# A change to a kernel

A Trainium2 kernel in raw Bass. Each change is traced through the code before it is run; then its result is given, and at the end why.

## The inputs

From the reference program:

~~~python
kernel_name = 'mk_dlrm_tower_d1_rec_r8_d7e81d'
~~~

The reference program's inputs, by name, type and shape:

~~~text
dense_ctx: float32 [512, 16]
ids: int32 [512, 32]
tbl_0: float32 [1000, 256]
tbl_1: float32 [1000, 256]
tbl_2: float32 [1250, 256]
tbl_3: float32 [12500, 256]
tbl_4: float32 [1000, 256]
tbl_5: float32 [1000, 256]
tbl_6: float32 [1000, 256]
tbl_7: float32 [1000, 256]
tbl_8: float32 [1250, 256]
tbl_9: float32 [1250, 256]
tbl_10: float32 [12500, 256]
tbl_11: float32 [1250, 256]
tbl_12: float32 [1000, 256]
tbl_13: float32 [1000, 256]
tbl_14: float32 [12500, 256]
tbl_15: float32 [12500, 256]
tbl_16: float32 [1000, 256]
tbl_17: float32 [12500, 256]
tbl_18: float32 [12500, 256]
tbl_19: float32 [1000, 256]
tbl_20: float32 [1250, 256]
tbl_21: float32 [12500, 256]
tbl_22: float32 [1250, 256]
tbl_23: float32 [12500, 256]
tbl_24: float32 [1250, 256]
tbl_25: float32 [1000, 256]
tbl_26: float32 [1000, 256]
tbl_27: float32 [1250, 256]
tbl_28: float32 [1250, 256]
tbl_29: float32 [1000, 256]
tbl_30: float32 [1250, 256]
tbl_31: float32 [1250, 256]
W_top1: float32 [512, 512]
b_top1: float32 [512]
W_top2: float32 [512, 256]
b_top2: float32 [256]
W_top3: float32 [256, 1]
~~~

## The kernel

This version passes the check below. Lines that stand in the diff are not repeated here, as marked.

~~~python
from contextlib import ExitStack
import concourse.bass as bass
from concourse import mybir
F32 = mybir.dt.float32
F32R = mybir.dt.float32r
I32 = mybir.dt.int32
ALU = mybir.AluOpType
# ... lines 8 to 13 stand in the diff
        bases.append(at)
        at += r
    return bases
def dlrm_tower(nc, ids, row_base, tables, ids_small, small_tables, small_rows, spread, dense_t, identity,
               w1_pairs, w1_dense, b1, w2, b2, w3, out):
    FPG, SMALL = P // QUAD, ids_small.shape[0]
    GROUPS, GPF = ids.shape[1], ids.shape[2]
    F = FPG * GPF + SMALL
    D = tables.shape[1]
    BATCH = ids_small.shape[1]
    JJ, H1 = w1_pairs.shape[1], w1_pairs.shape[2]
    H2 = w2.shape[1]
    ND = dense_t.shape[0]
    CHUNKS = BATCH // P
    GPC = GROUPS // CHUNKS
    KD = D // P
    N1, N2 = H1 // P, H2 // P
    VP, VC = small_rows.shape
    VE = VP // 16 * 16
    SKEW = F + 1
    HALF = F // 2
    K1 = F * HALF // P
# ... lines 36 to 57 stand in the diff
        def psum(name, shape):
            return ctx.enter_context(nc.psum_tensor(name, shape, F32))
        def sem(name):
            return ctx.enter_context(nc.semaphore(name))
# ... lines 62 to 81 stand in the diff
        packed = sb("packed", [P, K1, P])
        w1_sb = sb("w1_sb", [P, K1, H1])
        b1_sb = sb("b1_sb", [P, N1])
        w2_sb = sb("w2_sb", [P, N1, H2])
        b2_sb = sb("b2_sb", [P, N2])
        w3_sb = sb("w3_sb", [P, N2])
        h1 = sb("h1", [P, N1, P])
        h2 = sb("h2", [P, N2, P])
        y = sb("y", [1, BATCH])
        turned = psum("turned", [P, BANKS, KD, 2 * P])
        gram = psum("gram", [P, 2, QPG, TPQ, P])
        p1 = psum("p1", [P, N1, P])
# ... lines 94 to 103 stand in the diff
        dense_ready = sem("dense_ready")
        weights_in = sem("weights_in")
        bias_in = sem("bias_in")
        warm_ready = sem("warm_ready")
        idx_ready = sem("idx_ready")
# ... lines 109 to 117 stand in the diff
        quads_multiplied = sem("quads_multiplied")
        sums_act = sem("sums_act")
        sums_dve = sem("sums_dve")
        flip_done = sem("flip_done")
        both_ready = sem("both_ready")
        pack_done = sem("pack_done")
        packed_act = sem("packed_act")
        packed_dve = sem("packed_dve")
        p1_done = sem("p1_done")
        h1_ready = sem("h1_ready")
        h1_dve = sem("h1_dve")
        p2_done = sem("p2_done")
        h2_ready = sem("h2_ready")
        h2_dve = sem("h2_dve")
        p3_done = sem("p3_done")
# ... lines 133 to 148 stand in the diff
            t0 = (g % GPC * QPG + q) * TPQ
# ... lines 150 to 157 stand in the diff
        def packed_block(c, k):
            return both[:, c, k * P:(k + 1) * P]
        def last_pack(k):
            return (p1[:, k, :], turned[:, 0, 0, (k % 2) * P:(k % 2 + 1) * P])[k // 2]
        def last_p1(n):
            return gram[:, n // 2, n % 2, 0, :]
        def last_p2(n):
            return turned[:, 1 + n, 0, 0:P]
        last_p3 = p1[0:1, 0, :]
        def pair_runs():
            runs = []
            for x in range(JJ):
                for lo in range(0, x + HALF + 1, JJ):
                    first, last = max(lo, x + 1), min(lo + JJ - 1, x + HALF)
                    if first > last:
                        continue
                    at = HALF * x + first - x - 1
                    straight = min((F - 1 - lo) // JJ + 1, K1)
                    runs.append((0, straight, at, (lo // JJ * QUAD + x) * JJ + first % JJ, last - first + 1))
                    if straight < K1:
                        wrapped = lo + straight * JJ - F
                        row = (wrapped // JJ * QUAD + x + straight * JJ + 1) * JJ + first % JJ
                        count = K1 - straight
                        if x + (K1 - 1) * JJ == F - 1:
                            count -= 1
                        if count:
                            runs.append((straight, count, at, row, last - first + 1))
            return runs
        w1_rows = w1_pairs.rearrange("p j n -> (p j) n")
        RUNS = pair_runs()
        W1_DMAS, WEIGHT_DMAS = len(RUNS), len(RUNS) + 2
        def ordered(x):
            return x.rearrange("p (t n) -> p n t", n=FPG)
# ... lines 191 to 203 stand in the diff
            for k0, ks, at, row, run in RUNS:
                src = w1_rows[row:row + run, :]
                sp.dma_start(w1_sb[at:at + run, k0:k0 + ks, :],
                             bass.AP(src.tensor, src.offset, [[H1, run], [(QUAD + JJ) * JJ * H1, ks], [1, H1]])
                             ).then_inc(weights_in, 16)
            sp.dma_start(w1_sb[P - ND:, K1 - 1, :], w1_dense).then_inc(weights_in, 16)
            sp.dma_start(w2_sb[:, :, :], w2.rearrange("(k p) n -> p k n", p=P)).then_inc(weights_in, 16)
            sp.dma_start(b1_sb[:, :], b1).then_inc(bias_in, 16)
            sp.dma_start(b2_sb[:, :], b2).then_inc(bias_in, 16)
            sp.dma_start(w3_sb[:, :], w3).then_inc(bias_in, 16)
            sp.wait_ge(y_ready, CHUNKS)
            sp.dma_start(out, y[:, :]).then_inc(out_done, 16)
# ... lines 216 to 234 stand in the diff
                    pe.wait_ge(small_split, piece + 1)
# ... lines 236 to 264 stand in the diff
                for q in range(QPG):
                    for t in range(TPQ):
# ... lines 267 to 273 stand in the diff
            def pack(c):
                pe.wait_ge(both_ready, c + 1)
                pe.wait_ge(dense_ready, 1)
                if c:
                    pe.wait_ge(y_ready, c)
                for k in range(K1):
                    last = nc.tensor.transpose(p1[:, k, :], packed_block(c, k), ident[:, :])
                last.then_inc(pack_done, 1)
            def first_layer(c):
                pe.wait_ge(packed_act, c + 1)
                pe.wait_ge(weights_in, 16 * WEIGHT_DMAS)
                for n in range(N1):
                    for k in range(K1):
                        last = nc.tensor.matmul(p1[:, n, :], w1_sb[:, k, n * P:(n + 1) * P], packed[:, k, :],
                                                start=(k == 0), stop=(k == K1 - 1))
                last.then_inc(p1_done, 1)
            def second_layer(c):
                pe.wait_ge(h1_ready, c + 1)
                for n in range(N2):
                    for k in range(N1):
                        last = nc.tensor.matmul(p1[:, n, :], w2_sb[:, k, n * P:(n + 1) * P], h1[:, k, :],
                                                start=(k == 0), stop=(k == N1 - 1))
                last.then_inc(p2_done, 1)
            def third_layer(c):
                pe.wait_ge(h2_ready, c + 1)
                for k in range(N2):
                    last = nc.tensor.matmul(p1[0:1, 2, :], w3_sb[:, k:k + 1], h2[:, k, :],
                                            start=(k == 0), stop=(k == N2 - 1))
                last.then_inc(p3_done, 1)
# ... lines 303 to 330 stand in the diff
                if g and not late:
                    multiply(g - 1)
                    if done >= 0 and g % GPC == 1:
# ... lines 334 to 340 stand in the diff
            for _ in range(FILLERS):
                nc.tensor.matmul(turned[:, 1, 0, :], warm[:, 0:P], warm[:, :], start=True, stop=True)
            c = CHUNKS - 1
            pe.wait_ge(y_ready, c)
            for k in range(K1):
                if k % 2 == 0:
                    pe.wait_ge(both_ready, c + 1 + k // 2)
                last = nc.tensor.transpose(last_pack(k), packed_block(c, k), ident[:, :])
                if k % 2:
                    last.then_inc(pack_done, 1)
            for k in range(K1):
                pe.wait_ge((packed_act, packed_dve)[k // 2], (c + 1, 1)[k // 2])
                for n in range(N1):
                    last = nc.tensor.matmul(last_p1(n), w1_sb[:, k, n * P:(n + 1) * P], packed[:, k, :],
                                            start=(k == 0), stop=(k == K1 - 1))
                    if k == K1 - 1:
                        last.then_inc(p1_done, 1)
            for k in range(N1):
                pe.wait_ge((h1_ready, h1_dve)[k % 2], (c + k // 2 + 1, k // 2 + 1)[k % 2])
                for n in range(N2):
                    last = nc.tensor.matmul(last_p2(n), w2_sb[:, k, n * P:(n + 1) * P], h1[:, k, :],
                                            start=(k == 0), stop=(k == N1 - 1))
                    if k == N1 - 1:
                        last.then_inc(p2_done, 1)
            for k in range(N2):
                pe.wait_ge((h2_ready, h2_dve)[k], (c + 1, 1)[k])
                last = nc.tensor.matmul(last_p3, w3_sb[:, k:k + 1], h2[:, k, :], start=(k == 0), stop=(k == N2 - 1))
            last.then_inc(p3_done, 1)
        @block.scalar
        def _(act):
            def copy(dst, src):
                return nc.scalar.activation(dst, src, ACT.Copy)
            def round_small_table(k):
                for v in range(VC):
                    piece = k * VC + v
                    if v % (VC // LOADS[k]) == 0:
                        act.wait_ge(small_in[k][v * LOADS[k] // VC], 16)
                    if v == 0:
                        act.wait_ge(small_rest_in[k], 16)
# ... lines 380 to 404 stand in the diff
                    act.wait_ge(flip_done, g // GPC - 1)
                copy(quad_sums(g, 0), products(g, 0)).then_inc(sums_act, 1)
            def copy_packed(c):
                act.wait_ge(pack_done, c + 1)
                if c:
                    act.wait_ge(p1_done, c)
                copy(packed[:, :, :], p1[:, :, :]).then_inc(packed_act, 1)
            def finish_h1(c):
                act.wait_ge(p1_done, c + 1)
                act.wait_ge(bias_in, 16 * BIAS_DMAS)
                if c:
                    act.wait_ge(p2_done, c)
                for n in range(N1):
                    last = nc.scalar.activation(h1[:, n, :], p1[:, n, :], ACT.Relu, bias=b1_sb[:, n:n + 1])
                last.then_inc(h1_ready, 1)
            def finish_h2(c):
                act.wait_ge(p2_done, c + 1)
                if c:
                    act.wait_ge(p3_done, c)
                for n in range(N2):
                    last = nc.scalar.activation(h2[:, n, :], p1[:, n, :], ACT.Relu, bias=b2_sb[:, n:n + 1])
                last.then_inc(h2_ready, 1)
            def finish_y(c):
                act.wait_ge(p3_done, c + 1)
# ... lines 429 to 457 stand in the diff
                    copy_products(g - 1)
                    if done >= 0 and g % GPC == 1:
                        copy_packed(done)
                        finish_h1(done)
                    if done >= 0 and g % GPC == 2:
                        finish_h2(done)
            copy_products(GROUPS - 1)
            c = CHUNKS - 1
            act.wait_ge(pack_done, c + 1)
            act.wait_ge(p1_done, c)
            copy(packed[:, 0:K1 // 2, :], p1[:, 0:K1 // 2, :]).then_inc(packed_act, 1)
            act.wait_ge(p2_done, c)
            for n in range(0, N1, 2):
                act.wait_ge(p1_done, c + n + 1)
                nc.scalar.activation(h1[:, n, :], last_p1(n), ACT.Relu, bias=b1_sb[:, n:n + 1]).then_inc(h1_ready, 1)
            act.wait_ge(p2_done, c + 1)
            act.wait_ge(p3_done, c)
            nc.scalar.activation(h2[:, 0, :], last_p2(0), ACT.Relu, bias=b2_sb[:, 0:1]).then_inc(h2_ready, 1)
# ... lines 476 to 502 stand in the diff
                    dve.wait_ge(flip_done, g // GPC - 1)
                nc.vector.tensor_copy(quad_sums(g, 1), products(g, 1)).then_inc(sums_dve, 1)
            def flip(c, j0, j1):
                dve.wait_ge(sums_act, (c + 1) * GPC)
                dve.wait_ge(sums_dve, (c + 1) * GPC)
                if c:
                    dve.wait_ge(both_ready, c)
                nc.vector.transpose(flipped[:, j0 * F:j1 * F].rearrange("p (j i) -> p j i", i=F),
                                    sums[:, c % 2, j0:j1, :]).then_inc(flip_done, 1)
            def flip_chunk(c):
                flip(c, 0, F)
# ... lines 514 to 540 stand in the diff
            c = CHUNKS - 1
            flip(c, 0, FIRST_ROWS)
            dve.wait_ge(flip_done, c + 1)
            nc.vector.tensor_copy(pairs_out(c, 0, HALF), pairs(0, HALF)).then_inc(both_ready, 1)
            flip(c, FIRST_ROWS, F)
            dve.wait_ge(flip_done, c + 2)
            nc.vector.tensor_copy(pairs_out(c, HALF, F - 1), pairs(HALF, F - 1)).then_inc(both_ready, 1)
            dve.wait_ge(pack_done, c + 2)
            dve.wait_ge(p1_done, c)
            nc.vector.tensor_copy(packed[:, K1 // 2:, :], turned[:, 0, 0, :].rearrange("p (k b) -> p k b", b=P)
                                  ).then_inc(packed_dve, 1)
            dve.wait_ge(bias_in, 16 * BIAS_DMAS)
            dve.wait_ge(p2_done, c)
            for n in range(1, N1, 2):
                dve.wait_ge(p1_done, c + n + 1)
                nc.vector.tensor_scalar(h1[:, n, :], last_p1(n), b1_sb[:, n:n + 1], 0.0, ALU.add,
                                        ALU.max).then_inc(h1_dve, 1)
            dve.wait_ge(p2_done, c + 2)
            nc.vector.tensor_scalar(h2[:, 1, :], last_p2(1), b2_sb[:, 1:2], 0.0, ALU.add,
                                    ALU.max).then_inc(h2_dve, 1)
            dve.wait_ge(p3_done, c + 1)
            nc.vector.tensor_copy(ordered(y[:, c * P:]), last_p3.rearrange("p (n t) -> p n t", n=FPG)
                                  ).then_inc(y_ready, 1)
def kernel(**inputs):
    import numpy as np
    import concourse.bacc as bacc
    from concourse.bass_utils import run_bass_kernel_spmd
    n_small, pieces = 4, 8
    ids = np.asarray(inputs["ids"])
    batch, fields = ids.shape
    tables = [np.asarray(inputs[f"tbl_{f}"]) for f in range(fields)]
    w1, w2, w3 = (np.asarray(inputs[f"W_top{n}"]) for n in (1, 2, 3))
    n_pairs = fields * (fields - 1) // 2
    by_size = sorted(range(fields), key=lambda f: len(tables[f]))
    small = sorted(by_size[:n_small])
    gathered = [f for f in range(fields) if f not in small]
    at = np.array(gathered + small)
    v = len(tables[small[0]])
    assert all(len(tables[f]) == v for f in small) and v % pieces == 0 and v // pieces <= P
    per_gather = P // QUAD
    ids_gathered = ids[:, gathered].reshape(batch // QUAD, QUAD, -1, per_gather).transpose(3, 1, 0, 2)
    base = np.array(table_bases([len(tables[f]) for f in gathered]), np.float32)
    i, j = np.meshgrid(at, at, indexing="ij")
    a, b = np.minimum(i, j), np.maximum(i, j)
    row = np.where(i == j, n_pairs, a * fields - a * (a + 1) // 2 + b - a - 1)
    padded = np.concatenate([w1[:n_pairs], np.zeros((1, w1.shape[1]), w1.dtype)])
    order = row.reshape(fields, P // QUAD, -1).transpose(1, 0, 2).reshape(P, -1)
    arrays = {
        "ids": np.ascontiguousarray(ids_gathered.reshape(P, batch // QUAD, -1)),
        "row_base": np.repeat(base.reshape(-1, per_gather).T, QUAD, axis=0),
        "tables": np.concatenate([tables[f] for f in gathered]),
        "ids_small": np.ascontiguousarray(ids[:, small].T),
        "small_tables": np.stack([tables[f] for f in small]).reshape(n_small, v // pieces, pieces, -1),
        "small_rows": np.arange(v, dtype=np.float32).reshape(-1, pieces),
        "spread": np.repeat(np.eye(n_small, dtype=np.float32)[:, :, None], v // pieces, axis=2),
        "dense_t": np.ascontiguousarray(np.asarray(inputs["dense_ctx"]).T),
        "identity": np.eye(P, dtype=np.float32),
        "w1_pairs": padded[order],
        "w1_dense": w1[n_pairs:],
        "b1": np.ascontiguousarray(np.asarray(inputs["b_top1"]).reshape(-1, P).T),
        "w2": w2,
        "b2": np.ascontiguousarray(np.asarray(inputs["b_top2"]).reshape(-1, P).T),
        "w3": np.ascontiguousarray(w3[:, 0].reshape(-1, P).T),
    }
    nc = bacc.Bacc("TRN2", target_bir_lowering=False, num_devices=1)
    args = [nc.dram_tensor(name, a.shape, mybir.dt.from_np(a.dtype), kind="ExternalInput").ap()
            for name, a in arrays.items()]
    out = nc.dram_tensor("out", (1, batch), F32, kind="ExternalOutput").ap()
    dlrm_tower(nc, *args, out)
    result = run_bass_kernel_spmd(nc, [arrays], core_ids=[0]).results[0]["out"]
    return result.reshape(-1, 1)
~~~

## The check

Each version is built for the chip and then run in the instruction-level simulator with its race detector on. The run must end, and the outputs must be finite and agree with the reference within bounds. A version can fail by a data race, a semaphore race, a deadlock, NaN or inf, wrong values, a read of memory that it has not written, or a refusal by the build. The simulator fills memory that was never written with NaN and refuses most reads of bytes that still belong to an earlier tile.

## Change 1, to the kernel above

~~~diff
--- before.py
+++ after.py
@@ -8,6 +8,9 @@
 ACT = mybir.ActivationFunctionType
 P = 128
 QUAD = 32
+GATHERED_ROWS = (1250, 12500, 1000, 1000, 1250, 1250, 12500, 1250, 1000, 1000, 12500, 12500, 1000, 12500,
+                 12500, 1000, 1250, 12500, 1250, 12500, 1250, 1000, 1000, 1250, 1250, 1000, 1250, 1250)
+EXTRA = (2, 3)
 def table_bases(rows):
     bases, at = [], 0
     for r in rows:
@@ -36,22 +39,27 @@
     TPQ = 4
     QPG = 2
     TPC = P // FPG
-    UNITS = [tuple(range(j, min(j + 2, GPF))) for j in range(0, GPF, 2)]
-    UPG = len(UNITS)
+    LOOKUPS = SMALL + len(EXTRA)
+    HP = P // 2
+    PAIRS = GROUPS // 2
+    GPP = 2 * GPF - 1
+    SHARED = GPF - 1
+    EVEN, ODD = (0, 1, 2, 3), (4, 5, 6)
+    UNITS = ((0, 1), (2, 3), (4, 5), (SHARED,), (7, 8), (9, 10), (11, 12))
+    UPP = len(UNITS)
     BANKS = 3
-    ACT_UNITS, DVE_UNITS = (0, 2), (1, 3)
-    ACT_PARTS, DVE_PARTS = len(ACT_UNITS) + 1, len(DVE_UNITS)
-    ROW_GROUPS = 6
-    LOADS = (4, 2, 2, 2)
+    ROW_PAIRS = 4
+    LOADS = (4,) + (2,) * (LOOKUPS - 1)
     HOT_SLOTS = 5
     LOOKUP_LAG = 3
     WARM_UP = 30
-    FILLERS = 16
+    FILLERS = 8
     FIRST_ROWS = HALF + 1
-    LATE = 2 * GPC
+    LATE = 3 * GPC - 1
     BIAS_DMAS = 3
     assert D == 2 * P and F == QUAD and H1 == 4 * P and ND == HALF
-    assert UPG == 4 and QUAD == QPG * TPQ * FPG
+    assert QUAD == QPG * TPQ * FPG and GPF == 7 and len(GATHERED_ROWS) == FPG * GPF
+    assert sum(GATHERED_ROWS) == tables.shape[0] and all(GATHERED_ROWS[f] == VP * VC for f in EXTRA)
     with ExitStack() as ctx:
         def sb(name, shape, dt=F32):
             return ctx.enter_context(nc.sbuf_tensor(name, shape, dt))
@@ -62,20 +70,31 @@
         ids_sb = sb("ids_sb", [P, GROUPS, GPF], I32)
         base_sb = sb("base_sb", [P, GPF])
         idx = sb("idx", [P, GROUPS, GPF], I32)
-        ids_all = sb("ids_all", [P, SMALL, BATCH], I32)
+        ids_odd = sb("ids_odd", [P, GROUPS, GPF], I32)
+        base_odd = sb("base_odd", [P, GPF])
+        idx_shared = sb("idx_shared", [P, PAIRS], I32)
+        ids_few = sb("ids_few", [SMALL, BATCH], I32)
+        ids_few_f = sb("ids_few_f", [SMALL, BATCH])
+        spread_sb = sb("spread_sb", [SMALL, SMALL, VP])
+        lanes = sb("lanes", [P, QUAD])
+        ids_lanes = sb("ids_lanes", [P, GROUPS, QUAD])
+        ones = sb("ones", [P, VP])
+        ids_all = sb("ids_all", [VP, LOOKUPS, BATCH])
         small_rows_sb = sb("small_rows_sb", [VP, VC])
-        small_sb = sb("small_sb", [VP, SMALL, VC, D])
+        front = sb("front", [P, LOOKUPS * VC * D])
+        small_sb = front[0:VP, :].rearrange("p (k v d) -> p k v d", v=VC, d=D)
         warm = sb("warm", [P, 2 * P], F32R)
         warm_out = sb("warm_out", [P, 1])
         small_hi = sb("small_hi", [VP, HOT_SLOTS, D], F32R)
         small_lo = sb("small_lo", [VP, HOT_SLOTS, D], F32R)
         one_hot = sb("one_hot", [VP, HOT_SLOTS, BATCH], F32R)
-        looked_up = sb("looked_up", [P, KD, BATCH, SMALL])
+        looked_up = sb("looked_up", [P, GROUPS, KD, QUAD, LOOKUPS])
         ident = sb("ident", [P, P])
-        rows = sb("rows", [P, ROW_GROUPS, GPF, D])
-        e = sb("e", [P, 2, KD, QUAD * F])
-        sums = sb("sums", [P, 2, F, TPC])
-        flipped = sb("flipped", [P, F * F])
+        rows = sb("rows", [P, ROW_PAIRS, GPP, D])
+        e = front[:, 0:4 * KD * QUAD * F].rearrange("p (r k s x) -> p r k s x", r=2, s=2, k=KD)
+        sums_at, flipped_at = 4 * KD * QUAD * F, 4 * KD * QUAD * F + 2 * F * TPC
+        sums = front[:, sums_at:flipped_at].rearrange("p (c j t) -> p c j t", c=2, t=TPC)
+        flipped = front[:, flipped_at:flipped_at + F * F]
         both = sb("both", [P, CHUNKS, F * HALF])
         dense_sb = sb("dense_sb", [ND, BATCH])
         dense_turn = sb("dense_turn", [ND, CHUNKS, P])
@@ -94,10 +113,18 @@
         ids_in = sem("ids_in")
         base_in = sem("base_in")
         rows_in = sem("rows_in")
-        small_ids_in = [sem(f"small_ids_in{k}") for k in range(SMALL)]
-        small_in = [[sem(f"small_in{k}_{n}") for n in range(LOADS[k])] for k in range(SMALL)]
+        ids_odd_in = sem("ids_odd_in")
+        ids_few_in = sem("ids_few_in")
+        spread_in = sem("spread_in")
+        lanes_in = sem("lanes_in")
+        ids_few_ready = sem("ids_few_ready")
+        ids_lanes_ready = sem("ids_lanes_ready")
+        ids_spread = sem("ids_spread")
+        ids_ready = sem("ids_ready")
+        shared_ready = sem("shared_ready")
+        small_in = [[sem(f"small_in{k}_{n}") for n in range(LOADS[k])] for k in range(LOOKUPS)]
         ident_in = sem("ident_in")
-        small_rest_in = [sem(f"small_rest_in{k}") for k in range(SMALL)]
+        small_rest_in = [sem(f"small_rest_in{k}") for k in range(LOOKUPS)]
         dense_in = sem("dense_in")
         dense_ordered = sem("dense_ordered")
         dense_turned = sem("dense_turned")
@@ -109,9 +136,8 @@
         small_rounded = sem("small_rounded")
         small_split = sem("small_split")
         small_used = sem("small_used")
-        looked_act = sem("looked_act")
-        looked_dve = sem("looked_dve")
-        row_in = [[sem(f"row_in{g}_{j}") for j in range(GPF)] for g in range(ROW_GROUPS)]
+        looked = sem("looked")
+        row_in = [[sem(f"row_in{r}_{n}") for n in range(GPP)] for r in range(ROW_PAIRS)]
         turned_ready = sem("turned_ready")
         parts_act = sem("parts_act")
         parts_dve = sem("parts_dve")
@@ -133,16 +159,43 @@
         y_ready = sem("y_ready")
         out_done = sem("out_done")
         block = ctx.enter_context(nc.Block())
-        def unit_part(g, i):
-            part = e[:, g % 2, :, :].rearrange("p k (b f) -> p k b f", f=F)
-            return part[:, :, :, UNITS[i][0] * FPG:(UNITS[i][-1] + 1) * FPG]
-        def unit_turned(g, i):
-            width = len(UNITS[i]) * P
-            return turned[:, (g * UPG + i) % BANKS, :, 0:width].rearrange("p k (f b) -> p k b f", b=QUAD)
-        def small_part(g):
-            return e[:, g % 2, :, :].rearrange("p k (b f) -> p k b f", f=F)[:, :, :, F - SMALL:]
-        def small_rows_of(g):
-            return looked_up[:, :, g * QUAD:(g + 1) * QUAD, :]
+        def units_of(g):
+            return ODD if g % 2 else EVEN
+        def act_parts(g):
+            return 7 * (g // 2) + (7 if g % 2 else 4)
+        def dve_parts(g):
+            return 4 * (g // 2) + (4 if g % 2 else 2)
+        def by_act(i):
+            return i % 2 == 1
+        def unit_copies(p, i):
+            if by_act(i):
+                return 7 * p + (3, 4, 7)[i // 2]
+            return 4 * p + i // 2 + 1
+        def columns(g):
+            return e[:, g // 2 % 2, :, g % 2, :].rearrange("p k (b f) -> p k b f", f=F)
+        def gathered_unit(p, i):
+            if i == UNITS.index((SHARED,)):
+                both_groups = e[:, p % 2, :, :, :].rearrange("p k s (b f) -> p (k s) b f", f=F)
+                return both_groups[:, :, :, 0:FPG // 2]
+            f = FPG * (1 + 2 * (i if i < SHARED // 2 else i - 4))
+            return columns(2 * p + (i in ODD))[:, :, :, f:f + 2 * FPG]
+        def unit_turned(p, i):
+            bank = turned[:, (p * UPP + i) % BANKS, :, :]
+            if i == UNITS.index((SHARED,)):
+                return bank[:, 0, :].rearrange("p (n f b) -> p n b f", f=FPG // 2, b=QUAD)
+            return bank.rearrange("p k (f b) -> p k b f", b=QUAD)
+        def looked_of(k, kd):
+            return looked_up[:, :, kd, :, k]
+        def table_rows(k, p0, p1, v0, v1):
+            if k < SMALL:
+                return small_tables[k, p0:p1, v0:v1, :]
+            base = table_bases(GATHERED_ROWS)[EXTRA[k - SMALL]]
+            whole = tables[base:base + VP * VC, :].rearrange("(p v) d -> p v d", v=VC)
+            return whole[p0:p1, v0:v1, :]
+        def ids_bank(k):
+            if k == BANKS:
+                return p1[0:VP, :, :].rearrange("p n b -> p (n b)")
+            return turned[0:VP, k % (BANKS + 1), :, :].rearrange("p k b -> p (k b)")
         def products(g, q):
             return gram[:, g % 2, q, :, 0:F]
         def quad_sums(g, q):
@@ -150,8 +203,10 @@
             return sums[:, g // GPC % 2, :, t0:t0 + TPQ].rearrange("p j t -> p t j")
         def lookup_bank(k, kd):
             return gram[:, k % 2, kd, :, :].rearrange("p t b -> p (t b)")
+        def lookup_columns(k, kd):
+            return lookup_bank(k, kd).rearrange("p (g b) -> p g b", b=QUAD)
         def pairs(x0, x1):
-            whole = flipped[:, :]
+            whole = flipped
             return bass.AP(whole.tensor, whole.offset + SKEW * x0 + 1, [whole.ap[0], [SKEW, x1 - x0], [1, HALF]])
         def pairs_out(c, x0, x1):
             return both[:, c, x0 * HALF:x1 * HALF].rearrange("p (i s) -> p i s", s=HALF)
@@ -191,13 +246,12 @@
         @block.sync
         def _(sp):
             sp.dma_start(ids_sb[:, :, :], ids).then_inc(ids_in, 16)
-            for k in range(SMALL):
-                sp.dma_start(ids_all[:, k, :], ids_small[k:k + 1, :].broadcast_to([P, BATCH])
-                             ).then_inc(small_ids_in[k], 16)
-                sp.dma_start(small_sb[VE:, k, :, :], small_tables[k, VE:, :, :]).then_inc(small_rest_in[k], 16)
+            sp.dma_start(ids_few[:, :], ids_small).then_inc(ids_few_in, 16)
+            for k in range(LOOKUPS):
+                sp.dma_start(small_sb[VE:, k, :, :], table_rows(k, VE, VP, 0, VC)).then_inc(small_rest_in[k], 16)
                 for n in range(LOADS[k]):
                     pieces = slice(n * (VC // LOADS[k]), (n + 1) * (VC // LOADS[k]))
-                    sp.dma_start(small_sb[0:VE, k, pieces, :], small_tables[k, 0:VE, pieces, :]
+                    sp.dma_start(small_sb[0:VE, k, pieces, :], table_rows(k, 0, VE, pieces.start, pieces.stop)
                                  ).then_inc(small_in[k][n], 16)
                 if k == 0:
                     sp.dma_start(dense_sb[:, :], dense_t).then_inc(dense_in, 16)
@@ -216,19 +270,34 @@
             sp.wait_ge(out_done, 16)
         @block.gpsimd
         def _(pool):
-            for g in range(GROUPS):
-                if g < 2:
-                    pool.wait_ge(idx_ready, g + 1)
-                    nc.gpsimd.nop(nofuse=True)
-                if g >= ROW_GROUPS:
-                    pool.wait_ge(turned_ready, (g - ROW_GROUPS + 1) * UPG)
-                    nc.gpsimd.nop(nofuse=True)
-                for j in range(GPF):
-                    pool.indirect_dma_start(rows[:, g % ROW_GROUPS, j, :], None, tables,
-                                            bass.IndirectOffsetOnAxis(idx[:, g, j:j + 1], 0)
-                                            ).then_inc(row_in[g % ROW_GROUPS][j], 16)
+            for p in range(PAIRS):
+                for n in range(GPP):
+                    if p == 0 and n in (0, GPF):
+                        pool.wait_ge(idx_ready, 1 + n // GPF)
+                        nc.gpsimd.nop(nofuse=True)
+                    if p == 0 and n == SHARED:
+                        pool.wait_ge(shared_ready, 2)
+                        nc.gpsimd.nop(nofuse=True)
+                    if p >= ROW_PAIRS and n in (0, GPF):
+                        pool.wait_ge(turned_ready, (p - ROW_PAIRS) * UPP + (UPP if n else len(EVEN)))
+                        nc.gpsimd.nop(nofuse=True)
+                    if n == SHARED:
+                        its = idx_shared[:, p:p + 1]
+                    else:
+                        j = 1 + n if n < SHARED else n - SHARED
+                        its = idx[:, 2 * p + n // GPF, j:j + 1]
+                    pool.indirect_dma_start(rows[:, p % ROW_PAIRS, n, :], None, tables,
+                                            bass.IndirectOffsetOnAxis(its, 0)).then_inc(row_in[p % ROW_PAIRS][n], 16)
         @block.tensor
         def _(pe):
+            def spread_ids(k):
+                if k < SMALL:
+                    its, over = ids_few_f[:, :], spread_sb[:, k, :]
+                else:
+                    lane0 = HP + (k - SMALL) * QUAD
+                    its = ids_lanes[lane0:lane0 + QUAD, :, :].rearrange("p g b -> p (g b)")
+                    over = ones[lane0:lane0 + QUAD, :]
+                nc.tensor.matmul(ids_bank(k), over, its, start=True, stop=True).then_inc(ids_spread, 1)
             def look_up(k):
                 for v in range(VC):
                     piece = k * VC + v
@@ -236,29 +305,27 @@
                     for part, operand in enumerate((small_hi, small_lo)):
                         for kd in range(KD):
                             if v == 0 and part == 0 and k >= 2:
-                                pe.wait_ge((looked_act, looked_dve)[kd], k - 1)
+                                pe.wait_ge(looked, (k - 2) * KD + kd + 1)
                             last = nc.tensor.matmul(lookup_bank(k, kd),
                                                     operand[:, piece % HOT_SLOTS, kd * P:(kd + 1) * P],
                                                     one_hot[:, piece % HOT_SLOTS, :],
                                                     start=(v == 0 and part == 0), stop=(v == VC - 1 and part == 1))
                     last.then_inc(small_used, 1)
-            def turn(g, i):
-                u = g * UPG + i
+            def turn(p, i):
+                u = p * UPP + i
                 if u >= BANKS:
-                    g0, i0 = (u - BANKS) // UPG, (u - BANKS) % UPG
-                    if i0 in ACT_UNITS:
-                        pe.wait_ge(parts_act, g0 * ACT_PARTS + ACT_UNITS.index(i0) + 2)
-                    else:
-                        pe.wait_ge(parts_dve, g0 * DVE_PARTS + DVE_UNITS.index(i0) + 1)
-                for n, j in enumerate(UNITS[i]):
-                    pe.wait_ge(row_in[g % ROW_GROUPS][j], 16 * (g // ROW_GROUPS + 1))
+                    p0, i0 = (u - BANKS) // UPP, (u - BANKS) % UPP
+                    pe.wait_ge(parts_act if by_act(i0) else parts_dve, unit_copies(p0, i0))
+                for n, r in enumerate(UNITS[i]):
+                    pe.wait_ge(row_in[p % ROW_PAIRS][r], 16 * (p // ROW_PAIRS + 1))
                     for kd in range(KD):
-                        last = nc.tensor.transpose(turned[:, u % BANKS, kd, n * P:(n + 1) * P],
-                                                   rows[:, g % ROW_GROUPS, j, kd * P:(kd + 1) * P], ident[:, :])
+                        half, at = (0, kd * P) if r == SHARED else (kd, n * P)
+                        last = nc.tensor.transpose(turned[:, u % BANKS, half, at:at + P],
+                                                   rows[:, p % ROW_PAIRS, r, kd * P:(kd + 1) * P], ident[:, :])
                 last.then_inc(turned_ready, 1)
             def multiply(g):
-                pe.wait_ge(parts_act, (g + 1) * ACT_PARTS)
-                pe.wait_ge(parts_dve, (g + 1) * DVE_PARTS)
+                pe.wait_ge(parts_act, act_parts(g))
+                pe.wait_ge(parts_dve, dve_parts(g))
                 if g >= 2:
                     pe.wait_ge(sums_act, g - 1)
                     pe.wait_ge(sums_dve, g - 1)
@@ -267,7 +334,7 @@
                         for kd in range(KD):
                             for n in range(FPG):
                                 row = (q * TPQ + t) * FPG + n
-                                its = e[:, g % 2, kd, row * F:(row + 1) * F]
+                                its = e[:, g // 2 % 2, kd, g % 2, row * F:(row + 1) * F]
                                 last = nc.tensor.matmul(gram[QUAD * n:QUAD * (n + 1), g % 2, q, t, 0:F], its, its,
                                                         start=(kd == 0), stop=(kd == KD - 1))
                     last.then_inc(quads_multiplied, 1)
@@ -303,28 +370,37 @@
             pe.wait_ge(warm_ready, 1)
             for _ in range(WARM_UP):
                 nc.tensor.matmul(turned[:, 0, 0, :], warm[:, 0:P], warm[:, :], start=True, stop=True)
+            pe.wait_ge(spread_in, 16)
+            pe.wait_ge(ids_few_ready, 1)
             for k in range(SMALL):
+                spread_ids(k)
+            for k in range(LOOKUPS):
                 look_up(k)
+                if k < LOOKUPS - SMALL:
+                    pe.wait_ge(ids_lanes_ready, 2)
+                    pe.wait_ge(ids_ready, k + 1)
+                    spread_ids(SMALL + k)
                 if k == 2:
                     pe.wait_ge(ident_in, 16)
                     pe.wait_ge(dense_ordered, 1)
+                    pe.wait_ge(ids_ready, SMALL)
                     for c in range(CHUNKS):
                         last = nc.tensor.transpose(p1[:, c, 0:ND], dense_turn[:, c, :], ident[0:ND, 0:ND])
                     last.then_inc(dense_turned, 1)
-            pe.wait_ge(looked_act, SMALL)
-            pe.wait_ge(looked_dve, SMALL)
+            pe.wait_ge(ids_ready, LOOKUPS)
             for g in range(GROUPS):
                 done = g // GPC - 1
                 late = g > LATE
+                units = units_of(g)
                 if late:
                     multiply(g - 1)
                     if done >= 0 and g % GPC == 1:
                         pack(done)
                     if done >= 0 and g % GPC == 2:
                         second_layer(done)
-                for i in range(BANKS):
-                    turn(g, i)
-                    if late and g % GPC == 1 and i == 0:
+                for i in units[:-1]:
+                    turn(g // 2, i)
+                    if late and g % GPC == 1 and i == units[0]:
                         first_layer(done)
                 if done >= 0 and g % GPC == (2 if late else 3):
                     third_layer(done)
@@ -334,7 +410,7 @@
                         pack(done)
                     if done >= 0 and g % GPC == 2:
                         second_layer(done)
-                turn(g, BANKS)
+                turn(g // 2, units[-1])
                 if done >= 0 and g % GPC == 1 and not late:
                     first_layer(done)
             multiply(GROUPS - 1)
@@ -380,25 +456,31 @@
                     if piece >= HOT_SLOTS:
                         act.wait_ge(small_used, piece - HOT_SLOTS + 1)
                     copy(small_hi[:, piece % HOT_SLOTS, :], small_sb[:, k, v, :]).then_inc(small_rounded, 1)
-                    if v == LOOKUP_LAG and k:
-                        copy_looked(k - 1)
-                    if v == LOOKUP_LAG and k == 1:
+                    if v == LOOKUP_LAG and 0 < k <= LOOKUPS - SMALL:
+                        copy_ids(SMALL + k - 1)
+                    if k and v in (LOOKUP_LAG, LOOKUP_LAG + 2):
+                        copy_looked(k - 1, (v - LOOKUP_LAG) // 2)
+                    if v == LOOKUP_LAG + 1 and k == 1:
                         act.wait_ge(dense_in, 16)
                         copy(dense_turn[:, :, :].rearrange("p c (n t) -> p c n t", n=FPG),
                              dense_sb[:, :].rearrange("p (c t n) -> p c n t", n=FPG, c=CHUNKS)).then_inc(dense_ordered, 1)
                     if v == LOOKUP_LAG + 1 and k == 3:
                         act.wait_ge(dense_turned, 1)
                         copy(both[:, :, F * HALF - ND:], p1[:, 0:CHUNKS, 0:ND]).then_inc(dense_ready, 1)
-            def copy_looked(k):
+            def copy_ids(k):
+                act.wait_ge(ids_spread, k + 1)
+                copy(ids_all[:, k, :], ids_bank(k)).then_inc(ids_ready, 1)
+            def copy_looked(k, kd):
                 act.wait_ge(small_used, k * VC + VC)
-                copy(looked_up[:, 0, :, k], lookup_bank(k, 0)).then_inc(looked_act, 1)
-            def copy_small(g):
-                if g >= 2:
-                    act.wait_ge(quads_multiplied, (g - 1) * QPG)
-                copy(small_part(g), small_rows_of(g)).then_inc(parts_act, 1)
-            def copy_unit(g, i):
-                act.wait_ge(turned_ready, g * UPG + i + 1)
-                copy(unit_part(g, i), unit_turned(g, i)).then_inc(parts_act, 1)
+                copy(looked_of(k, kd), lookup_columns(k, kd)).then_inc(looked, 1)
+            def copy_looked_rows(g):
+                if g >= 4:
+                    act.wait_ge(quads_multiplied, (g - 3) * QPG)
+                copy(columns(g)[:, :, :, F - SMALL:], looked_up[:, g, :, :, 0:SMALL]).then_inc(parts_act, 1)
+                copy(columns(g)[:, :, :, EXTRA[0]:EXTRA[-1] + 1], looked_up[:, g, :, :, SMALL:]).then_inc(parts_act, 1)
+            def copy_unit(p, i):
+                act.wait_ge(turned_ready, p * UPP + i + 1)
+                copy(gathered_unit(p, i), unit_turned(p, i)).then_inc(parts_act, 1)
             def copy_products(g):
                 act.wait_ge(quads_multiplied, g * QPG + 1)
                 if g // GPC >= 2:
@@ -429,29 +511,38 @@
                 copy(ordered(y[:, c * P:(c + 1) * P]), p1[0:1, 2, :].rearrange("p (n t) -> p n t", n=FPG)
                      ).then_inc(y_ready, 1)
             act.dma_start(base_sb[:, :], row_base).then_inc(base_in, 16)
+            act.dma_start(spread_sb[:, :, :], spread).then_inc(spread_in, 16)
+            act.dma_start(ids_odd[HP:, :, :], ids[0:HP, :, :]).then_inc(ids_odd_in, 16)
+            act.dma_start(base_odd[HP:, :], row_base[0:HP, :]).then_inc(ids_odd_in, 16)
             act.dma_start(small_rows_sb[:, :], small_rows).then_inc(rows_in, 16)
+            for f in range(len(EXTRA)):
+                lane0 = HP + f * QUAD
+                act.dma_start(lanes[lane0:lane0 + QUAD, :], identity[0:QUAD, 0:QUAD]).then_inc(lanes_in, 16)
             act.dma_start(ident[:, :], identity).then_inc(ident_in, 16)
             act.wait_ge(warm_ready, 1)
             copy(warm_out[:, :], warm[:, 0:1].bitcast(F32))
             for k in range(SMALL):
+                copy_ids(k)
+            for k in range(LOOKUPS):
                 round_small_table(k)
-            copy_looked(SMALL - 1)
-            act.wait_ge(looked_act, SMALL)
-            act.wait_ge(looked_dve, SMALL)
+            for kd in range(KD):
+                copy_looked(LOOKUPS - 1, kd)
+            act.wait_ge(looked, LOOKUPS * KD)
             for g in range(GROUPS):
                 done = g // GPC - 1
                 late = g > LATE
+                mine = [i for i in units_of(g) if by_act(i)]
                 if late:
                     copy_products(g - 1)
                     if done >= 0 and g % GPC == 1:
                         copy_packed(done)
                     if done >= 0 and g % GPC == 2:
                         finish_h2(done)
-                copy_small(g)
-                for i in ACT_UNITS:
-                    copy_unit(g, i)
-                    if late and g % GPC == 1 and i == 0:
-                        finish_h1(done)
+                copy_looked_rows(g)
+                for i in mine:
+                    copy_unit(g // 2, i)
+                if late and g % GPC == 1:
+                    finish_h1(done)
                 if done >= 0 and g % GPC == (2 if late else 3):
                     finish_y(done)
                 if g and not late:
@@ -476,27 +567,20 @@
         @block.vector
         def _(dve):
             def split_small_table(k):
-                dve.wait_ge(small_ids_in[k], 16)
+                dve.wait_ge(ids_ready, k + 1)
                 for v in range(VC):
                     piece = k * VC + v
                     if piece >= HOT_SLOTS:
                         dve.wait_ge(small_used, piece - HOT_SLOTS + 1)
-                    nc.vector.tensor_scalar(one_hot[:, piece % HOT_SLOTS, :], ids_all[0:VP, k, :],
+                    nc.vector.tensor_scalar(one_hot[:, piece % HOT_SLOTS, :], ids_all[:, k, :],
                                             small_rows_sb[:, v:v + 1], None, ALU.is_equal)
                     dve.wait_ge(small_rounded, piece + 1)
                     nc.vector.tensor_tensor(small_lo[:, piece % HOT_SLOTS, :], small_sb[:, k, v, :],
                                             small_hi[:, piece % HOT_SLOTS, :].bitcast(F32), ALU.subtract
                                             ).then_inc(small_split, 1)
-                    if v == LOOKUP_LAG and k:
-                        copy_looked(k - 1)
-            def copy_looked(k):
-                dve.wait_ge(small_used, k * VC + VC)
-                nc.vector.tensor_copy(looked_up[:, 1, :, k], lookup_bank(k, 1)).then_inc(looked_dve, 1)
-            def copy_unit(g, i):
-                if g >= 2:
-                    dve.wait_ge(quads_multiplied, (g - 1) * QPG)
-                dve.wait_ge(turned_ready, g * UPG + i + 1)
-                nc.vector.tensor_copy(unit_part(g, i), unit_turned(g, i)).then_inc(parts_dve, 1)
+            def copy_unit(p, i):
+                dve.wait_ge(turned_ready, p * UPP + i + 1)
+                nc.vector.tensor_copy(gathered_unit(p, i), unit_turned(p, i)).then_inc(parts_dve, 1)
             def copy_products(g):
                 dve.wait_ge(quads_multiplied, g * QPG + 2)
                 if g // GPC >= 2:
@@ -514,27 +598,39 @@
                 dve.wait_ge(flip_done, c + 1)
                 nc.vector.tensor_copy(pairs_out(c, 0, F - 1), pairs(0, F - 1)).then_inc(both_ready, 1)
             nc.vector.memset(warm[:, :].bitcast(F32), 0.0).then_inc(warm_ready, 1)
+            nc.vector.memset(ones[:, :], 1.0).then_inc(ids_lanes_ready, 1)
             dve.wait_ge(ids_in, 16)
             dve.wait_ge(base_in, 16)
             nc.vector.tensor_tensor(idx[:, 0, :], ids_sb[:, 0, :], base_sb[:, :], ALU.add).then_inc(idx_ready, 1)
+            dve.wait_ge(ids_few_in, 16)
+            nc.vector.tensor_copy(ids_few_f[:, :], ids_few[:, :]).then_inc(ids_few_ready, 1)
             nc.vector.tensor_tensor(idx[:, 1:, :], ids_sb[:, 1:, :],
                                     base_sb[:, None, :].broadcast_to([P, GROUPS - 1, GPF]), ALU.add
                                     ).then_inc(idx_ready, 1)
+            dve.wait_ge(ids_odd_in, 32)
+            nc.vector.tensor_scalar(idx_shared[0:HP, :], ids_sb[0:HP, 0::2, 0], base_sb[0:HP, 0:1], None, ALU.add
+                                    ).then_inc(shared_ready, 1)
+            nc.vector.tensor_scalar(idx_shared[HP:, :], ids_odd[HP:, 1::2, 0], base_odd[HP:, 0:1], None, ALU.add
+                                    ).then_inc(shared_ready, 1)
             dve.wait_ge(rows_in, 16)
-            for k in range(SMALL):
+            split_small_table(0)
+            dve.wait_ge(lanes_in, 16 * len(EXTRA))
+            nc.vector.tensor_tensor(ids_lanes[HP:, :, :],
+                                    ids_sb[HP:, :, 0:1].broadcast_to([HP, GROUPS, QUAD]),
+                                    lanes[HP:, None, :].broadcast_to([HP, GROUPS, QUAD]), ALU.mult
+                                    ).then_inc(ids_lanes_ready, 1)
+            for k in range(1, LOOKUPS):
                 split_small_table(k)
-            copy_looked(SMALL - 1)
-            dve.wait_ge(looked_act, SMALL)
-            dve.wait_ge(looked_dve, SMALL)
             for g in range(GROUPS):
                 if g > LATE:
                     copy_products(g - 1)
                     if g % GPC == 0:
                         flip_chunk(g // GPC - 1)
-                copy_unit(g, DVE_UNITS[0])
+                mine = [i for i in units_of(g) if not by_act(i)]
+                copy_unit(g // 2, mine[0])
                 if g and g <= LATE:
                     copy_products(g - 1)
-                copy_unit(g, DVE_UNITS[1])
+                copy_unit(g // 2, mine[1])
                 if g and g % GPC == 0 and g <= LATE:
                     flip_chunk(g // GPC - 1)
             copy_products(GROUPS - 1)
~~~

### Trace

1. Hunks in order:
   - Constants GATHERED_ROWS and EXTRA.
   - LOOKUPS=6, HP=64, PAIRS, GPP=13, UPP=7, ROW_PAIRS=4, FILLERS=8, LATE=11.
   - New SBUF buffers. `front` carries small_sb, e, sums and flipped.
   - New semaphores; `looked` replaces two.
   - Helpers for parts, columns, turned views and ids banks.
   - SP loads of ids_few and six tables.
   - Pool gathers 13 rows per pair.
   - PE: spread_ids, look_up, turn, multiply and the main loop.
   - ACT: copy_ids, copy_looked, copy_looked_rows and copy_unit.
   - DVE: waits removed; idx_shared, ids_lanes and ones added.

2. Shapes. BATCH=512, GROUPS=16, GPC=4, CHUNKS=4, F=32, HALF=16, K1=4, VP=125, VC=8 and VE=112 fit the printed products and bank sizes. PSUM is unchanged: turned 3 banks, gram 4, p1 1.

3. Is there SBUF space? In bytes per partition:
   - front 49152, rows 53248, looked_up 24576, ids_all 12288, one_hot 10240, small_hi and small_lo 10240, both 8192, w1 8192, w2 4096.
   - ids_few and ids_few_f 4096, ids_lanes 2048, spread 2000, packed 2048, dense pair 4096, h1 2048, h2 1024, y 2048.
   - The rest is about 3.7 KB.
   - The sum is about 203300, against about 208 KiB. It fits by over 9 KB.

4. Carving of front (12288 floats). e takes 0..8191, sums 8192..10239, flipped 10240..11263. Table k takes 2048k onwards, so e lies over tables 0..3, sums over 4 and flipped over 5. Can e be written while a table is still read?
   - ACT's first e write follows `act.wait_ge(looked, LOOKUPS * KD)` = 12. That follows small_used 48, which follows small_split 48 from DVE's last small_lo read.
   - DVE's first e write waits turned_ready 1, which PE raises only after look_up(5), itself after small_split 48. DVE's small_lo reads waited small_rounded, so ACT's reads and the loads lie behind it too.
   - `pairs` now takes offset 10240 from the AP. Its largest reach is 33*30+16=1006, below 1024.

5. Spreading the ids.
   - For k<4, lhsT is [4,125] and rhs [4,512], giving field k's ids on 125 partitions.
   - For k=4,5, lane0 is 64 and 96. ids_lanes holds id*eye, written from ids_sb[HP:,:,0:1], fields 2 and 3 of gather 0. The ones-matmul gives column g*32+b. Local ids without a base match small_rows, as `table_rows` uses "(p v)" like the host reshape.
   - Start partitions 64 and 96 are legal row tiles.
   - All new inputs of one DVE instruction start at partition 0 or all at 64.

6. ids banks: k=0,1,2 go to turned 0..2, k=3 to p1, k=4 to turned 0, k=5 to turned 1. Is turned 0 rewritten too soon? `pe.wait_ge(ids_ready, k + 1)` with k=0 and k=1 covers the copies of ids 0 and 1. The p1 dense transposes wait `ids_ready, SMALL`. The main turns wait ids_ready 6. Each row-tile write into a reused bank is thus ordered after its predecessor; warm-up and spread(0) overlap in array rows and run in order.

7. Does the prologue block?
   - DVE gives ids_few_ready before the tables; PE spreads four; ACT copies four; DVE splits table 0; PE looks up 0, then waits ids_lanes_ready 2.
   - The memset gives 1, and the lanes product after split_small_table(0) gives 2. Table 0 needs nothing from spread(4).
   - ACT at k=1, v=3 waits ids_spread 5, then small_used 8. At k=2, v=3 it waits ids_spread 6. PE reaches both without anything that ACT does later: spread(4) follows look_up(0), spread(5) follows look_up(1).
   - look_up(2) waits looked 1 and 2, made at k=1, v=3 and v=5. look_up(3) waits 3 and 4. ACT's piece 11 needs small_used 7, its piece 13 needs 9, within look_up(0) and look_up(1).
   - dense_turned comes after look_up(2); ACT reads it at k=3. No cycle.

8. Gathers. n=0..5 use j=1..6 of the even group, n=7..12 use j=1..6 of the odd one, and n=6 uses idx_shared: even ids on 0..63, odd on 64..127 through ids_odd. Both halves are written before shared_ready 2. At p=4, n=0 waits turned_ready 4 (units 0..3 read rows 0..6) and n=7 waits 7. At p=7 these are 25 and 28. Every slot is read before reuse, and each row_in semaphore is consumed before its next DMA.

9. Layout. Unit 0 goes to columns 4..11, unit 2 to 20..27, unit 4 to 4..11 of the odd group. Shared: turned column = kd*128+s*64+f*32+b. unit_turned splits it with n=2kd+s, and the e view merges (k s), whose strides 2048 and 1024 merge. Columns 2:4 and 28:32 come from looked_up. All 32 columns are written.

10. Counts. ACT adds 2+units 1,3 = 4, then 2+unit 5 = 3, so 7 per pair. (3,4,7) matches. DVE adds 2+2, and 1..4 match. PE u=3 waits unit 0 (DVE 1), u=4 waits unit 1 (ACT 3), u=5 waits unit 2 (DVE 2), u=6 waits unit 3 (ACT 4). multiply(0) waits 4 and 2; multiply(15) waits 56 and 32.

11. DVE lost its `quads_multiplied` wait, and the shared copy of an even group also writes the odd half. Is e overwritten under multiply?
    - At g=4 copy_looked_rows waits only 2, group 0. The shared copy also touches group 1's half, needing 4. ACT's copy_products(2) at g=3 already waited 5.
    - DVE at g=4 follows copy_products(2), waiting 6; at g=5 it follows copy_products(3), waiting 8, covering group 1.
    - Late groups run copy_products(g-1) still earlier. Ordered by semaphore.

12. gram: multiply(0) could hit lookup banks of k=4, but parts_act 4 follows looked 12 on ACT.

13. Main loop order.
    - g=4: DVE copies unit 0, products(3), unit 2, then flips. PE turn(2,3) needs only unit 0.
    - g=5: PE does multiply(4), pack(0), turn(2,6), first_layer(0). ACT does unit 5, products(4), packed, h1.
    - g=7: third_layer follows units 4,5; finish_y follows unit 5.
    - g=12 (late): multiply(11) first, DVE products(11) and flip(2) before its units.
    - g=13: first_layer(2) follows turn(6,4), and ACT finishes h1 after unit 5, whose turn follows first_layer. PE's packed_act 3 was given before.
    - g=14: second_layer(2), finish_h2(2), third_layer after units 0..2, then turn(7,3); ACT copies unit 3, then y. No cycle.

14. Tail: fillers write turned bank 1 after multiply(15), which waits every part copy. The last pack waits y_ready 3.

15. Semaphore races: each new counter has one incrementing engine, or waits for the full sum (ids_odd_in 32, lanes_in 32). The table-length tuple is guarded by its sum assertion; it is not compared here with the host tables.

16. Forecast: a pass. The riskiest access is the shared unit's write into the odd half of e, closed by ACT's earlier `act.wait_ge(quads_multiplied, g * QPG + 1)` in copy_products. Residual risk lies in builder rules for the new views and the row lengths.

Verdict before the run: it passes the check (chance of passing: 86 in 100).

### Result

The version passed the check. It also gave the right result on a Trainium2 chip.

## Why change 1 passed

A near version was refused by the build:

~~~text
AssertionError: ran out of SBUF while allocating tensor h2 (dt.float32[128, 2, 128]); need 1024B, have 192B (base=229152, top=229344)
  line 703, in kernel: dlrm_tower(nc, *args, out)
  line 107, in dlrm_tower: h2 = sb("h2", [P, N2, P])
  line 65, in sb: return ctx.enter_context(nc.sbuf_tensor(name, shape, dt))
~~~

From that version to this one (the hunks that bear on the fault; 4 others are left out):

~~~diff
--- before.py
+++ after.py
@@ -92,7 +92,8 @@
         ident = sb("ident", [P, P])
         rows = sb("rows", [P, ROW_PAIRS, GPP, D])
-        e = front[:, 0:4 * KD * QUAD * F].rearrange("p (r s k x) -> p r s k x", r=2, s=2, k=KD)
-        sums = sb("sums", [P, 2, F, TPC])
-        flipped = sb("flipped", [P, F * F])
+        e = front[:, 0:4 * KD * QUAD * F].rearrange("p (r k s x) -> p r k s x", r=2, s=2, k=KD)
+        sums_at, flipped_at = 4 * KD * QUAD * F, 4 * KD * QUAD * F + 2 * F * TPC
+        sums = front[:, sums_at:flipped_at].rearrange("p (c j t) -> p c j t", c=2, t=TPC)
+        flipped = front[:, flipped_at:flipped_at + F * F]
         both = sb("both", [P, CHUNKS, F * HALF])
         dense_sb = sb("dense_sb", [ND, BATCH])
@@ -206,5 +207,5 @@
             return lookup_bank(k, kd).rearrange("p (g b) -> p g b", b=QUAD)
         def pairs(x0, x1):
-            whole = flipped[:, :]
+            whole = flipped
             return bass.AP(whole.tensor, whole.offset + SKEW * x0 + 1, [whole.ap[0], [SKEW, x1 - x0], [1, HALF]])
         def pairs_out(c, x0, x1):
~~~

The change needs room for many new buffers, and the space comes from `front`: `sums` and `flipped` become views of it. In the near version they were separate tensors of 8192 and 4096 bytes per partition. Its build stopped at `h2`, with base=229152 and top=229344: 192 bytes left for 1024. Taking out 12288 puts that base at 216864, and `h2` and `y` then end at 219936, 9408 below the top. The limit comes from the message and the sizes from the code.

The price is aliasing. `front` holds six tables of 2048 floats. `e` covers floats 0 to 8191 (tables 0 to 3), `sums` 8192 to 10239 (table 4), `flipped` 10240 to 11263 (part of table 5). ACT may write `e` only after `act.wait_ge(looked, LOOKUPS * KD)`, which is 12. That rests on small_used 48 and so on small_split 48, DVE's last table read. DVE's first write into `e` waits for turned_ready, raised after `look_up(5)`. `sums` is written after products that need those parts, and `flipped` after `sums`. `pairs` keeps the view's offset through `whole.offset`. The near run shows only the space limit; what a missing wait would do is not run.

The trace in hindsight. The forecast was right. Steps 3 and 4 decided it: the byte sum, and the waits that keep `e`, `sums` and `flipped` off live tables. Recounted, the sum is 203296 bytes, agreeing with "about 203300". The message supports it: 229152 - 12288 + 1024 + 2048 = 219936, which is 203552 above a start of 16384. That start is an inference from the DMA scratch the Trainium skill names. The result settles the doubt of step 16 about builder rules for the new views, and, for the length tuple left open in step 15, shows only that the parts the kernel uses match the host tables: the total, and the starts and lengths of the two tables in `EXTRA`. The pass on a chip is reported separately from the simulator's.

To carry over. When scratch buffers are folded into a staging buffer to make room, total the bytes against the allocator's limit, then show that the first write of each new view follows the last read of the staged data it covers.
